# A change to a kernel

A Trainium2 kernel in raw Bass. Each change is traced through the code before it is run; then its result is given, and at the end why.

## The inputs

From the reference program:

~~~python
kernel_name = 'mk_gnn_preln_d4_gnn_r32_c1ab6c'
~~~

The reference program's inputs, by name, type and shape:

~~~text
x: float32 [3125, 128]
src: int32 [103125]
dst: int32 [103125]
edge_type_8: int32 [103125]
L0_gnn_W_root: float32 [128, 128]
L0_gnn_W_rel: float32 [128, 128]
L0_gnn_b_rel: float32 [128]
L0_gnn_gamma: float32 [128]
L0_gnn_beta: float32 [128]
L1_gnn_W_self0: float32 [128, 128]
L1_gnn_W_neigh0: float32 [128, 128]
L1_gnn_b0: float32 [128]
L1_gnn_W_self1: float32 [128, 128]
L1_gnn_W_neigh1: float32 [128, 128]
L1_gnn_b1: float32 [128]
L2_gnn_W_src: float32 [128, 128]
L2_gnn_b_src: float32 [128]
L2_gnn_W_dst: float32 [128, 128]
L2_gnn_b_dst: float32 [128]
L2_gnn_att: float32 [8, 16]
L2_gnn_bias_out: float32 [128]
L2_gnn_ln_gamma: float32 [128]
L2_gnn_ln_beta: float32 [128]
L3_gnn_w1: float32 [8, 128, 128]
L3_gnn_sl1: float32 [128, 128]
L3_gnn_b1: float32 [128]
L3_gnn_w2: float32 [8, 128, 128]
L3_gnn_sl2: float32 [128, 128]
L3_gnn_b2: float32 [128]
~~~

## The kernel

This version passes the check below. Parts that the changes do not touch are left out, as marked.

~~~python
from contextlib import ExitStack
import concourse.bass as bass
from concourse import mybir
F32 = mybir.dt.float32
I32 = mybir.dt.int32
ALU = mybir.AluOpType
ACT = mybir.ActivationFunctionType
AX = mybir.AxisListType
ENG = mybir.EngineType
P = 128
N = 3125
E = 103125
NT = -(-N // P)
NP = NT * P
LAST = N - (NT - 1) * P
ET = -(-E // P)
U = 13
IT = ET // U
BATCHES = ((0, 3), (3, 7), (7, 10), (10, U))
SPAN = ((0, 7), (7, U))
W = 4096 + P
R = 8
HEADS = 8
HD = P // HEADS
NCH = 8
CH = NP // NCH
EPS = 1e-5
BIG = 1e30
LEAD = 4
assert ET % U == 0 and ET * P >= E and CH * 4 <= 2048
class Lane:
    def __init__(self, eng, sem):
        self.eng, self.sem, self.n = eng, sem, 0
    def after(self, *marks):
        if self.n:
            self.eng.wait_ge(self.sem, self.n)
        for sem, n in marks:
            self.eng.wait_ge(sem, n)
        return self.eng
    def need(self, *marks):
        for sem, n in marks:
            self.eng.wait_ge(sem, n)
        return self.eng
    def did(self, ins):
        ins.then_inc(self.sem, 1)
        self.n += 1
        return (self.sem, self.n)
    def now(self):
        return (self.sem, self.n)
class Dma:
    def __init__(self, sem):
        self.sem, self.n = sem, 0
    def did(self, ins):
        ins.then_inc(self.sem, 16)
        self.n += 16
        return (self.sem, self.n)
    def now(self):
        return (self.sem, self.n)
def build(nc, a, out):
    with ExitStack() as ctx:
        def sem(name):
            return ctx.enter_context(nc.semaphore(name))
        def sb(name, shape, dt=F32):
            return ctx.enter_context(nc.sbuf_tensor(name, shape, dt))
        V = Lane(nc.vector, sem("s_dve"))
        A = Lane(nc.scalar, sem("s_act"))
        T = Lane(nc.tensor, sem("s_pe"))
        G = Lane(nc.gpsimd, sem("s_pool"))
        hot_n, mm_n, add_n = sem("s_onehot"), sem("s_product"), sem("s_added")
        tr_n, trc_n, rl_n, lk_n = sem("s_hotT"), sem("s_hotT_copied"), sem("s_relu"), sem("s_leaky")
        lg_n, lgc_n = sem("s_logits"), sem("s_logits_copied")
        s_row = [sem(f"s_row{k}") for k in range(U)]
        s_win = [sem(f"s_win{k}") for k in range(U)]
        s_save = [sem(f"s_save{g}") for g in range(len(BATCHES))]
        s_lgout = sem("s_logits_out")
        s_lp = [sem("s_probA"), sem("s_probB")]
        s_xe = [sem("s_rowsA"), sem("s_rowsB")]
        msg_n, pb_n = sem("s_msg"), sem("s_pbc")
        cnt = {}
        START = 16
        for s in (s_lgout, *s_save, *s_row, *s_win, *s_lp, *s_xe):
            cnt[s] = 0
        for s in (hot_n, mm_n, add_n, tr_n, trc_n, rl_n, lk_n, lg_n, lgc_n, msg_n, pb_n):
            nc.vector.sem_inc(s, START)
            cnt[s] = START
        X = sb("X", [P, NT, P])
        H = sb("H", [P, NT, P])
        HT = sb("HT", [P, NP])
        B1 = sb("B1", [P, NT, P])
        B1T = B1[:, :, :].rearrange("p t d -> p (t d)")
        invdeg = sb("invdeg", [P, NP])
        acc = sb("acc", [P, 2, W])
        buffers = sb("edge_buffers", [P, 4, U, P])
        rows = buffers[:, 0]
        hot = buffers[:, 1]
        win = buffers[:, 2]
        pbc = buffers[:, 3]
        hotT = pbc
        srcs = sb("srcs", [P, ET + U], I32)
        relidx = sb("relidx", [P, ET + U], I32)
        rel = sb("rel", [P, ET + U])
        d0 = sb("d0", [P, ET + U + 1], I32)
        d0row = sb("d0row", [1, IT + 1, 16], I32)
        iota_i = sb("iota_i", [P, P], I32)
        iota = sb("iota", [P, P])
        ident = sb("ident", [P, P])
        ones = sb("ones", [P, P])
        Wt = {n: sb("w_" + n, [P, P]) for n in ("L0_rel", "L0_root", "L1_s0", "L1_n0", "L1_s1", "L1_n1",
                                                "L3_sl1", "L3_sl2")}
        wrel = sb("wrel", [P, R, P])
        bcol = {n: sb("c_" + n, [P, 1]) for n in ("L0_b_rel", "L0_gamma", "L0_beta", "L2_att")}
        bfull = {n: sb("f_" + n, [P, P]) for n in ("L1_b0", "L1_b1", "L3_b1", "L3_b2", "L2_bias_out",
                                                   "L2_ln_gamma", "L2_ln_beta")}
        w_sd = sb("w_sd", [P, 2 * P])
        b_sd = sb("b_sd", [P, 2 * P])
        attm = sb("attm", [P, HEADS])
        st = {n: sb("st_" + n, [P, NT]) for n in ("sum", "mean", "var", "sd", "rstd")}
        st["sd8"] = sb("st_rden", [P, NT, HEADS])
        bn = {n: sb("bn_" + n, [P, 1]) for n in ("sum", "mean", "ss", "var", "sd", "rstd", "scale")}
        rl = sb("rl", [P, 3, P])
        lk = sb("lk", [P, 3, P])
        lgs = sb("lgs", [P, U * HEADS])
        prob = sb("prob", [P, U, HEADS])
        lg = sb("lg", [P, ET, HEADS])
        fst = sb("fst", [P, ET])
        lst = sb("lst", [P, ET])
        dstr = {n: sb("dstr_" + n, [P, ET], I32) for n in ("own", "prev", "next")}
        car = sb("car", [P, 2 * HEADS])
        cs = sb("cs", [HEADS, 4, P])
        pb = [ctx.enter_context(nc.psum_tensor(f"bank{i}", [P, 512], F32)) for i in range(8)]
        stage = [b[:, 0:R, :] for b in (rows, hot, win, pbc)]
        def dram(name, shape):
            return nc.dram_tensor(name, shape, F32, kind="Internal").ap()
        tabs = [dram(f"tab{i}", [NP, P]) for i in range(3)]
        xs_t, xd_t = dram("xs_t", [NP, P]), dram("xd_t", [W, P])
        rel_t = dram("rel_t", [R * NP, P])
        xs_e = dram("xs_e", [IT, P, U, P])
        lg_e = dram("lg_e", [ET * P, HEADS])
        pr_e = dram("pr_e", [ET * P, HEADS])
        s_in = Dma(sem("s_in"))
        s_x = Dma(sem("s_x"))
        s_par = Dma(sem("s_par"))
        mz = V.did(V.after().memset(X[:, NT - 1, :], 0.0))
        mz2 = V.did(V.after().memset(srcs[:, ET:ET + U], 0))
        V.did(V.after().memset(rel[:, ET:ET + U], 0.0))
        V.did(V.after().memset(relidx[:, ET:ET + U], 0))
        d0z = V.did(V.after().memset(d0[:, ET:ET + U + 1], 0))
        onz = V.did(V.after().memset(ones[:, :], 1.0))
        nc.sync.wait_ge(*mz)
        s_x.did(nc.sync.dma_start(X[:, 0:NT - 1, :], a["x"][0:(NT - 1) * P, :].rearrange("(t p) d -> p t d", p=P)))
        s_x.did(nc.sync.dma_start(X[0:LAST, NT - 1, :], a["x"][(NT - 1) * P:N, :]))
        typ = B1T[:, 0:ET].bitcast(I32)
        dcol = B1T[:, ET:2 * ET].bitcast(I32)
        nc.sync.wait_ge(*d0z)
        s_in.did(nc.sync.dma_start(srcs[:, 0:ET], a["src_col"]))
        s_in.did(nc.sync.dma_start(typ, a["type_col"]))
        s_in.did(nc.sync.dma_start(dcol, a["dst_col"]))
# ... lines 158 to 161 left out
               "L1_s1": a["L1_gnn_W_self1"], "L1_n1": a["L1_gnn_W_neigh1"]}
        wraw = {n: win[:, j, :] for j, n in enumerate(raw)}
        for n, src in raw.items():
            s_par.did(nc.sync.dma_start(wraw[n], src))
        for dst, k in ((Wt["L0_rel"], "L0_gnn_W_rel"), (Wt["L0_root"], "L0_gnn_W_root"),
                       (w_sd[:, 0:P], "L2_gnn_W_src"), (w_sd[:, P:2 * P], "L2_gnn_W_dst"),
                       (Wt["L3_sl1"], "L3_gnn_sl1"), (Wt["L3_sl2"], "L3_gnn_sl2")):
            s_par.did(nc.sync.dma_start(dst[:, :], a[k]))
        s_par.did(nc.sync.dma_start(wrel[:, :, :], a["L3_gnn_w1"].rearrange("r d e -> d r e")))
        for n, k in (("L0_b_rel", "L0_gnn_b_rel"), ("L0_gamma", "L0_gnn_gamma"), ("L0_beta", "L0_gnn_beta")):
            s_par.did(nc.sync.dma_start(bcol[n][:, :], a[k].rearrange("(d a) -> d a", a=1)))
        s_par.did(nc.sync.dma_start(bcol["L2_att"][:, :], a["L2_gnn_att"].rearrange("h (c a) -> (h c) a", a=1)))
        for dst, k in ((bfull["L1_b0"], "L1_gnn_b0"), (bfull["L1_b1"], "L1_gnn_b1"),
                       (bfull["L3_b1"], "L3_gnn_b1"), (bfull["L3_b2"], "L3_gnn_b2"),
                       (b_sd[:, 0:P], "L2_gnn_b_src"), (b_sd[:, P:2 * P], "L2_gnn_b_dst"),
                       (bfull["L2_bias_out"], "L2_gnn_bias_out"), (bfull["L2_ln_gamma"], "L2_gnn_ln_gamma"),
                       (bfull["L2_ln_beta"], "L2_gnn_ln_beta")):
            s_par.did(nc.sync.dma_start(dst[:, :], a[k].rearrange("(a d) -> a d", a=1).to_broadcast([P, P])))
        G.did(G.after().memset(ident[:, :], 0.0))
        idn = G.did(G.after().affine_select(out=ident[:, :], in_=ident[:, :], compare_op=ALU.not_equal, fill=1.0,
                                            base=0, pattern=[[-1, P]], channel_multiplier=1))
        io = G.did(G.after().iota(iota_i[:, :], pattern=[[1, P]], base=0, channel_multiplier=0))
        G.did(G.after().memset(attm[:, :], 1.0))
        G.did(G.after().affine_select(out=attm[:, :], in_=attm[:, :], compare_op=ALU.is_ge, fill=0.0,
                                      base=0, pattern=[[-HD, HEADS]], channel_multiplier=1))
        am = G.did(G.after().affine_select(out=attm[:, :], in_=attm[:, :], compare_op=ALU.is_ge, fill=0.0,
                                           base=HD - 1, pattern=[[HD, HEADS]], channel_multiplier=-1))
        V.did(V.after(io).tensor_copy(iota[:, :], iota_i[:, :]))
        V.did(V.after(s_in.now()).scalar_tensor_tensor(out=relidx[:, 0:ET], in0=typ, scalar=float(NP),
                                                       in1=srcs[:, 0:ET], op0=ALU.mult, op1=ALU.add))
        tabled = V.did(V.after().tensor_tensor(rel[:, 0:ET], dcol, d0[:, 0:ET], ALU.subtract))
        V.did(V.after().tensor_copy(d0row[0:1, :, 0:U], d0[0:1, 0:ET + U].rearrange("p (i k) -> p i k", k=U)))
        tabled = V.now()
        V.did(V.after(am, s_par.now()).tensor_scalar(attm[:, :], attm[:, :], bcol["L2_att"][:, 0:1], None, ALU.mult))
        V.did(V.after().tensor_tensor(fst[:, :], dstr["own"][:, :], dstr["prev"][:, :], ALU.not_equal))
        V.did(V.after().tensor_tensor(lst[:, :], dstr["own"][:, :], dstr["next"][:, :], ALU.not_equal))
        T.need(idn, s_par.now())
        for j, n in enumerate(raw):
            tw = T.did(nc.tensor.transpose(pb[4][:, j * P:(j + 1) * P], wraw[n], ident[:, :]))
        A.need(tw)
        for j, n in enumerate(raw):
            A.did(nc.scalar.activation(Wt[n][:, :], pb[4][:, j * P:(j + 1) * P], ACT.Copy))
        wt_ready = A.now()
        last_evac = {b: wt_ready for b in (4, 5, 6, 7)}
        rot = [0]
        def groups(per_bank=4):
            for g in range(0, NT, per_bank):
                b = 4 + rot[0] % 4
                rot[0] += 1
                yield b, list(range(g, min(g + per_bank, NT)))
        def turn(src_tiles, evac, *marks):
            T.need(*marks)
            for b, tiles in groups():
                T.need(last_evac[b])
                for j, t in enumerate(tiles):
                    m = T.did(nc.tensor.transpose(pb[b][:, j * P:(j + 1) * P], src_tiles(t), ident[:, :]))
                last_evac[b] = evac(pb[b][:, 0:len(tiles) * P], tiles, m)
        def product(terms, evac, *marks, per_bank=4):
            T.need(*marks)
            for b, tiles in groups(per_bank):
                T.need(last_evac[b])
                w = 512 // per_bank
                for j, t in enumerate(tiles):
                    for n, (lhs, rhs) in enumerate(terms):
                        m = nc.tensor.matmul(pb[b][:, j * w:(j + 1) * w], lhs[:, t * P:(t + 1) * P], rhs,
                                             start=(n == 0), stop=(n == len(terms) - 1))
                    m = T.did(m)
                last_evac[b] = evac(pb[b][:, 0:len(tiles) * w], tiles, m)
        def tiles_of(arr, tiles):
            return arr[:, tiles[0]:tiles[-1] + 1, :].rearrange("p t d -> p (t d)")
        def cols_of(arr, tiles):
            return arr[:, tiles[0] * P:(tiles[-1] + 1) * P]
        def to(dst, view, func=ACT.Copy):
            def evac(ps, tiles, m):
                A.need(m)
                return A.did(nc.scalar.activation(view(dst, tiles), ps, func))
            return evac
        def add_to_x(ps, tiles, m):
            V.after(m)
            xv = tiles_of(X, tiles)
            return V.did(nc.vector.tensor_tensor(xv, xv, ps, ALU.add))
        def plus_row(dst, row, then=None):
            def evac(ps, tiles, m):
                V.after(m)
                w = row.shape[1]
                rb = row[:, :].unsqueeze(1).to_broadcast([P, len(tiles), w])
                m = V.did(nc.vector.tensor_tensor(dst[:, tiles[0]:tiles[-1] + 1, :],
                                                  ps.rearrange("p (t d) -> p t d", d=w), rb, ALU.add))
                return then(tiles, m) if then else m
            return evac
        def plus_own(ps, tiles, m):
            V.after(m)
            m = V.did(nc.vector.tensor_tensor(tiles_of(H, tiles), ps, tiles_of(B1, tiles), ALU.add))
            A.did(A.after(m).activation(tiles_of(H, tiles), tiles_of(H, tiles), ACT.Relu))
            return m
        def bc(col):
            return col.unsqueeze(2).to_broadcast([P, NT, P])
        def normalise(src, dst):
            V.did(V.after().tensor_reduce(st["sum"][:, :], src[:, :, :], AX.X, ALU.add))
            V.did(V.after().tensor_scalar(st["mean"][:, :], st["sum"][:, :], 1.0 / P, None, ALU.mult))
            m = V.did(V.after().tensor_tensor(dst[:, :, :], src[:, :, :], bc(st["mean"][:, :]), ALU.subtract))
            m = A.did(A.after(m).activation(B1[:, :, :], dst[:, :, :], ACT.Square))
            V.did(V.after(m).tensor_reduce(st["var"][:, :], B1[:, :, :], AX.X, ALU.add))
            m = V.did(V.after().tensor_scalar(st["var"][:, :], st["var"][:, :], 1.0 / P, EPS, ALU.mult, ALU.add))
            m = A.did(A.after(m).activation(st["sd"][:, :], st["var"][:, :], ACT.Sqrt))
            return V.did(V.after(m).reciprocal(st["rstd"][:, :], st["sd"][:, :]))
        def pre_norm():
            normalise(X, H)
            return V.did(V.after().scalar_tensor_tensor(out=H[:, :, :], in0=H[:, :, :], scalar=0.0,
                                                        in1=bc(st["rstd"][:, :]), op0=ALU.max, op1=ALU.mult))
        s_tab = Dma(sem("s_tab"))
        def write_table(tab, src, mark):
            nc.sync.wait_ge(*mark)
            return s_tab.did(nc.sync.dma_start(tab.rearrange("(t p) d -> p t d", p=P), src[:, :, :]))
        def batch_of(k):
            return next(b for b, (lo, hi) in enumerate(BATCHES) if lo <= k < hi)
        def one_hot(k, col):
            return nc.vector.tensor_scalar(hot[:, k, :], iota[:, :], rel[:, bass.ds(col, 1)], None, ALU.is_equal)
        def first_hots():
            for k in range(LEAD):
                one_hot(k, k).then_inc(hot_n, 1)
        def clear_acc(n):
            ins = V.after().memset(acc[:, 0:n, 0:NP + P], 0.0)
            ins.then_inc(add_n, 1)
            cnt[add_n] += 1
        def first_nodes(eng, tile):
            row = d0row[0:1, tile // U, 0:U]
            return nc.values_load_multi_w_load_instructions(row, engines=(eng,), min_val=0, max_val=N)[1]
        def add_window(k, i, first, base, mmbase, n):
            nc.vector.wait_ge(mm_n, mmbase + i * U + (k + 1))
            nc.vector.wait_ge(add_n, base + i * U + k)
            av = acc[:, 0:n, bass.ds(first, P)]
            pv = pb[k % 4][:, 0:n * P].rearrange("p (a w) -> p a w", a=n)
            nc.vector.tensor_tensor(av, av, pv, ALU.add).then_inc(add_n, 1)
        def bank_free(k, i, base):
            nc.tensor.wait_ge(add_n, base + i * U + (k - 3 if k else 0))
        def gather_rows(table, index):
            for t in range(ET):
                k = t % U
                if t >= U:
                    nc.gpsimd.wait_ge(mm_n, cnt[mm_n] + t - U + 1)
                nc.gpsimd.indirect_dma_start(
                    rows[:, k, :], None, table[:, :],
                    bass.IndirectOffsetOnAxis(ap=index[:, t:t + 1], axis=0)).then_inc(s_row[k], 16)
        def edge_sum(table, index, ready, with_degree=False, beside=None):
            n = 2 if with_degree else 1
            clear_acc(n)
            nc.gpsimd.wait_ge(*tabled)
            nc.gpsimd.wait_ge(*ready)
            nc.gpsimd.wait_ge(mm_n, cnt[mm_n])
            gather_rows(table, index)
            V.after()
            first_hots()
            if beside:
                beside()
            base = {s: cnt[s] for s in (hot_n, mm_n, add_n, *s_row)}
            for i in range(IT):
                first = first_nodes(ENG.DVE, i * U)
                for k in range(U):
                    nc.tensor.wait_ge(hot_n, base[hot_n] + i * U + (k + 1))
                    bank_free(k, i, base[add_n])
                    nc.tensor.wait_ge(s_row[k], base[s_row[k]] + i * 16 + 16)
                    m = nc.tensor.matmul(pb[k % 4][:, 0:P], rows[:, k, :], hot[:, k, :], start=True, stop=True)
                    if with_degree:
                        m = nc.tensor.matmul(pb[k % 4][:, P:2 * P], ones[:, :], hot[:, k, :], start=True, stop=True)
                    m.then_inc(mm_n, 1)
                    one_hot((k + LEAD) % U, i * U + (k + LEAD)).then_inc(hot_n, 1)
                    add_window(k, i, first[k], base[add_n], base[mm_n], n)
            cnt[hot_n] += ET + LEAD
            cnt[mm_n] += ET
            cnt[add_n] += ET
            for s in s_row:
                cnt[s] += 16 * IT
            V.need((add_n, cnt[add_n]), (hot_n, cnt[hot_n]))
            return (add_n, cnt[add_n])
        AT = acc[:, 0, 0:NP]
        DG = acc[:, 1, 0:NP]
        V.need(s_x.now())
        h = pre_norm()
        tab = write_table(tabs[0], H, h)
        turn(lambda t: H[:, t, :], to(HT, cols_of), h)
        summed = edge_sum(tabs[0], srcs, tab, with_degree=True)
        for c in range(NCH):
            b = 4 + c % 4
            T.need(last_evac[b], A.now(), summed)
# ... lines 347 to 354 left out
        V.did(V.after().tensor_scalar(bn["mean"][:, :], bn["sum"][:, :], 1.0 / N, None, ALU.mult))
        m = V.did(V.after().tensor_scalar(B1T[:, :], B1T[:, :], bn["mean"][:, 0:1], None, ALU.subtract))
# ... lines 357 to 360 left out
        V.did(V.after(m).reciprocal(bn["rstd"][:, :], bn["sd"][:, :]))
        m = V.did(V.after().tensor_tensor(bn["scale"][:, :], bn["rstd"][:, :], bcol["L0_gamma"][:, :], ALU.mult))
        m = A.did(A.after(m).activation(HT[:, :], B1T[:, :], ACT.Relu, bias=bcol["L0_beta"][:, 0:1],
                                        scale=bn["scale"][:, 0:1]))
        turn(lambda t: HT[:, t * P:(t + 1) * P], add_to_x, m)
        h = pre_norm()
        A.need(T.now())
        tab = write_table(tabs[1], H, h)
        turn(lambda t: H[:, t, :], to(HT, cols_of), h)
        def own1():
            product([(HT, Wt["L1_s0"][:, :])], plus_row(B1, bfull["L1_b0"]), A.now())
            V.did(V.after().tensor_scalar(invdeg[:, :], DG, 1.0, None, ALU.max))
            V.did(V.after().reciprocal(invdeg[:, :], invdeg[:, :]))
        edge_sum(tabs[1], srcs, tab, beside=own1)
        m = V.did(V.after().tensor_tensor(AT, AT, invdeg[:, :], ALU.mult))
        V.need(tab)
        product([(AT, Wt["L1_n0"][:, :])], plus_own, m)
        tab = write_table(tabs[2], H, A.now())
        A.need(T.now())
        turn(lambda t: H[:, t, :], to(HT, cols_of), A.now())
        V.need(T.now())
        def own2():
            product([(HT, Wt["L1_s1"][:, :])], add_to_x, A.now())
            V.did(V.after().tensor_tensor(X[:, :, :], X[:, :, :],
                                          bfull["L1_b1"][:, :].unsqueeze(1).to_broadcast([P, NT, P]), ALU.add))
        edge_sum(tabs[2], srcs, tab, beside=own2)
        m = V.did(V.after().tensor_tensor(AT, AT, invdeg[:, :], ALU.mult))
        product([(AT, Wt["L1_n1"][:, :])], add_to_x, m)
        V.need(tab)
        h = pre_norm()
        A.need(T.now())
        turn(lambda t: H[:, t, :], to(HT, cols_of), h)
        both = acc[:, :, :].rearrange("p a w -> p (a w)")[:, 0:NT * 2 * P].rearrange("p (t d) -> p t d", d=2 * P)
        V.need(T.now())
        product([(HT, w_sd[:, :])], plus_row(both, b_sd), A.now(), per_bank=2)
        nc.sync.wait_ge(*V.now())
        s_tab.did(nc.sync.dma_start(xs_t.rearrange("(t p) d -> p t d", p=P), both[:, :, 0:P]))
        t2 = s_tab.did(nc.sync.dma_start(xd_t[0:NP, :].rearrange("(t p) d -> p t d", p=P), both[:, :, P:2 * P]))
        for q, s in enumerate((*s_save, s_lgout)):
            lo, hi = q * P // (len(s_save) + 1), (q + 1) * P // (len(s_save) + 1)
            nc.sync.dma_start(xd_t[NP + lo:NP + hi, :], ones[lo:hi, :]).then_inc(s, 16)
            cnt[s] += 16
            nc.sync.wait_ge(s, cnt[s])
        tab = s_tab.now()
        TS = [k % 2 for k in range(U - 1)] + [2]
        TB = [(0, 1, 5)[s] for s in TS]
        EB = [(2, 3, 6)[s] for s in TS]
        def load_window(k, tile):
            first = nc.sync.value_load(d0[0:1, bass.ds(tile, 1)], min_val=0, max_val=N)
            return nc.sync.dma_start(win[:, k, :], xd_t[bass.ds(first, P), :])
        nc.gpsimd.wait_ge(*tab)
        nc.sync.wait_ge(*tab)
        nc.sync.wait_ge(mm_n, cnt[mm_n])
        nc.gpsimd.wait_ge(mm_n, cnt[mm_n])
        nc.tensor.wait_ge(*A.now())
        with nc.allow_non_contiguous_dma(reason="window rows"):
            for k in range(U):
                load_window(k, k).then_inc(s_win[k], 16)
                cnt[s_win[k]] += 16
        V.after()
        first_hots()
        V.did(V.after(T.now()).tensor_tensor(H[:, :, :], H[:, :, :],
                                             bfull["L2_bias_out"][:, :].unsqueeze(1).to_broadcast([P, NT, P]), ALU.add))
        base = dict(cnt)
        A.after()
        def turn_hot(k):
            nc.tensor.transpose(pb[TB[k]][:, 0:P], hot[:, k, :], ident[:, :]).then_inc(tr_n, 1)
        def copy_hot(k):
            nc.scalar.activation(hotT[:, k, :], pb[TB[k]][:, 0:P], ACT.Copy).then_inc(trc_n, 1)
        for k in (0, 1):
            nc.tensor.wait_ge(hot_n, base[hot_n] + k + 1)
            turn_hot(k)
        nc.scalar.wait_ge(tr_n, base[tr_n] + 1)
        copy_hot(0)
        for t in range(ET):
            k = t % U
            b = batch_of(k)
            if t >= U and k == BATCHES[b][0]:
                nc.gpsimd.wait_ge(s_save[b], cnt[s_save[b]] + (t // U) * 16)
            nc.gpsimd.indirect_dma_start(
                rows[:, k, :], None, xs_t[:, :],
                bass.IndirectOffsetOnAxis(ap=srcs[:, t:t + 1], axis=0)).then_inc(s_row[k], 16)
        for i in range(IT):
            n0 = i * U
            first = first_nodes(ENG.SP, n0 + U)
            for lo, hi in BATCHES:
                nc.sync.wait_ge(mm_n, base[mm_n] + n0 + hi)
                for k in range(lo, hi):
                    nc.sync.dma_start(win[:, k, :], xd_t[bass.ds(first[k], P), :]).then_inc(s_win[k], 16)
            nc.sync.wait_ge(lgc_n, base[lgc_n] + i + 1)
            nc.sync.dma_start(lg_e.rearrange("(t p) h -> p t h", p=P)[:, bass.ds(n0, U), :],
                              lgs[:, :].rearrange("p (k h) -> p k h", k=U)).then_inc(s_lgout, 16)
            def logits(j):
                nc.tensor.wait_ge(lk_n, base[lk_n] + n0 + (j + 1))
                nc.tensor.matmul(pb[4][:, j * HEADS:(j + 1) * HEADS], lk[:, TS[j], :], attm[:, :],
                                 start=True, stop=True).then_inc(lg_n, 1)
            for k in range(U):
                nc.tensor.wait_ge(hot_n, base[hot_n] + n0 + (k + 3))
                nc.tensor.wait_ge(trc_n, base[trc_n] + n0 + (k + 1))
                turn_hot((k + 2) % U)
                nc.scalar.wait_ge(tr_n, base[tr_n] + n0 + (k + 2))
                copy_hot((k + 1) % U)
                nc.tensor.wait_ge(s_win[k], base[s_win[k]] + i * 16)
                nc.tensor.wait_ge(lk_n, base[lk_n] + n0 + (k - 1))
                nc.tensor.matmul(pb[EB[k]][:, 0:P], win[:, k, :], hotT[:, k, :], start=True, stop=False)
                nc.tensor.wait_ge(s_row[k], base[s_row[k]] + i * 16 + 16)
                nc.tensor.matmul(pb[EB[k]][:, 0:P], rows[:, k, :], ident[:, :], start=False,
                                 stop=True).then_inc(mm_n, 1)
                nc.scalar.wait_ge(mm_n, base[mm_n] + n0 + (k + 1))
                nc.scalar.wait_ge(lk_n, base[lk_n] + n0 + (k - 1))
                nc.scalar.activation(rl[:, TS[k], :], pb[EB[k]][:, 0:P], ACT.Relu, scale=0.8).then_inc(rl_n, 1)
                g = batch_of(k)
                lo, hi = BATCHES[g]
                if k == hi - 1:
                    nc.scalar.dma_start(xs_e[bass.ds(i, 1), :, lo:hi, :].rearrange("i p k d -> (i p) (k d)"),
                                        rows[:, lo:hi, :].rearrange("p k d -> p (k d)")).then_inc(s_save[g], 16)
                nc.vector.wait_ge(tr_n, base[tr_n] + n0 + (k + 1))
                one_hot((k + LEAD) % U, n0 + (k + LEAD)).then_inc(hot_n, 1)
                nc.vector.wait_ge(rl_n, base[rl_n] + n0 + (k + 1))
                nc.vector.wait_ge(lg_n, base[lg_n] + n0 + (k - 1 if k > 1 else 0))
                nc.vector.scalar_tensor_tensor(out=lk[:, TS[k], :], in0=pb[EB[k]][:, 0:P], scalar=0.2,
                                               in1=rl[:, TS[k], :], op0=ALU.mult, op1=ALU.add).then_inc(lk_n, 1)
                if k == 2:
                    nc.tensor.wait_ge(lgc_n, base[lgc_n] + i)
                if k > 1:
                    logits(k - 2)
            logits(U - 2)
            logits(U - 1)
            nc.scalar.wait_ge(lg_n, base[lg_n] + n0 + U)
            nc.scalar.wait_ge(s_lgout, base[s_lgout] + i * 16)
            nc.scalar.activation(lgs[:, :], pb[4][:, 0:U * HEADS], ACT.Copy).then_inc(lgc_n, 1)
        for s in (mm_n, trc_n, rl_n, lk_n, lg_n):
            cnt[s] += ET
# ... lines 494 to 511 left out
        def scan(v, f, heads, backward):
            turned = slice(None, None, -1) if backward else slice(None)
            fs = f[:, turned]
            for vs in [v[:, turned, h] for h in range(HEADS)] if heads else [v[:, turned]]:
                V.did(V.after().tensor_tensor_scan(vs, fs, vs, -BIG, ALU.add, ALU.max))
            V.did(V.after().tensor_tensor_scan(fs, fs, fs, 0.0, ALU.min, ALU.min))
# ... lines 518 to 563 left out
        def load_edges(g, it):
            lo, hi = SPAN[g]
            nc.sync.dma_start(rows[:, lo:hi, :].rearrange("p k d -> p (k d)"),
                              xs_e[bass.ds(it, 1), :, lo:hi, :].rearrange("i p k d -> (i p) (k d)")
                              ).then_inc(s_xe[g], 16)
            nc.sync.dma_start(prob[:, lo:hi, :],
                              pr_e.rearrange("(t p) h -> p t h", p=P)[:, bass.ds(it * U + lo, hi - lo), :]
                              ).then_inc(s_lp[g], 16)
# ... lines 572 to 578 left out
        def attend(i, load_next):
# ... lines 580 to 594 left out
            for k in range(U):
                if k in (0, 3):
# ... lines 597 to 600 left out
                    nc.scalar.wait_ge(s_lp[ga], base[s_lp[ga]] + i * 16)
                    nc.scalar.wait_ge(mm_n, base[mm_n] + i * U + (hi - U))
                    nc.scalar.activation(pbc[:, lo:hi, :].rearrange("p k (h c) -> p (k h) c", c=HD), pg,
                                         ACT.Copy).then_inc(pb_n, 1)
                nc.tensor.wait_ge(hot_n, base[hot_n] + i * U + (k + 1))
                bank_free(k, i, base[add_n])
                if k in (0, SPAN[1][0]):
                    g = int(k > 0)
                    nc.tensor.wait_ge(msg_n, base[msg_n] + i * 2 + (g + 1))
                    nc.tensor.wait_ge(pb_n, base[pb_n] + i * 2 + (g + 1))
                nc.tensor.matmul(pb[k % 4][:, 0:P], win[:, k, :], hot[:, k, :], start=True, stop=True)
                nc.tensor.matmul(pb[k % 4][:, P:2 * P], pbc[:, k, :], hot[:, k, :], start=True,
                                 stop=True).then_inc(mm_n, 1)
                one_hot((k + LEAD) % U, i * U + (k + LEAD)).then_inc(hot_n, 1)
                add_window(k, i, first[k], base[add_n], base[mm_n], 2)
        for i in range(IT):
# ... lines 617 to 627 left out
        done = (add_n, cnt[add_n])
        def to_rden(ps, tiles, m):
            V.after(m)
            d = ps.rearrange("p (t h c) -> p t h c", h=HEADS, c=HD)[:, :, :, 0]
            r8 = rden[:, tiles[0]:tiles[-1] + 1, :]
            V.did(nc.vector.tensor_scalar(r8, d, 1e-30, None, ALU.max))
            return V.did(V.after().reciprocal(r8, r8))
        def weigh(ps, tiles, m):
            V.after(m)
            k = len(tiles) * HEADS
            b1, hv = tiles_of(B1, tiles), tiles_of(H, tiles)
            rb = rden[:, tiles[0]:tiles[-1] + 1, :].rearrange("p t h -> p (t h)").unsqueeze(2).to_broadcast([P, k, HD])
            m = V.did(nc.vector.tensor_tensor(b1.rearrange("p (k c) -> p k c", c=HD),
                                              ps.rearrange("p (k c) -> p k c", c=HD), rb, ALU.mult))
            V.did(V.after().tensor_tensor(hv, hv, b1, ALU.add))
            return m
        turn(lambda t: DG[:, t * P:(t + 1) * P], to_rden, done)
        turn(lambda t: AT[:, t * P:(t + 1) * P], weigh, done)
        def bcr(n):
            return bfull[n][:, :].unsqueeze(1).to_broadcast([P, NT, P])
# ... lines 648 to 656 left out
        s_rt = [Dma(sem(f"s_rtab{j}")) for j in range(len(stage))]
        wload = s_par.now()
        def relation_tables(*marks):
            T.need(*marks)
            for t in range(NT):
                sl = t % len(stage)
                for half in (0, 1):
                    b = 4 + 2 * (t % 2) + half
                    T.need(last_evac[b])
                    m = T.did(nc.tensor.matmul(pb[b][:, :], HT[:, t * P:(t + 1) * P],
                                               wrel[:, 4 * half:4 * half + 4, :].rearrange("d r e -> d (r e)"),
                                               start=True, stop=True))
                    dst = stage[sl][:, 4 * half:4 * half + 4, :].rearrange("p r e -> p (r e)")
                    if half == 0:
                        A.need(m, s_rt[sl].now())
                        last_evac[b] = ma = A.did(nc.scalar.activation(dst, pb[b][:, :], ACT.Copy))
                    else:
                        V.need(m, s_rt[sl].now())
                        last_evac[b] = mv = V.did(nc.vector.tensor_copy(dst, pb[b][:, :]))
                nc.sync.wait_ge(*ma)
                nc.sync.wait_ge(*mv)
                s_rt[sl].did(nc.sync.dma_start(
                    rel_t.rearrange("(r t p) e -> t p r e", r=R, p=P)[t], stage[sl]))
            for s in s_rt[1:]:
                nc.gpsimd.wait_ge(*s.now())
            V.need(s_rt[1].now())
            return s_rt[0].now()
        V.need((hot_n, cnt[hot_n]))
        ready = relation_tables(A.now(), s_par.now())
        wused = T.now()
        nc.sync.wait_ge(*wused)
        w2 = s_par.did(nc.sync.dma_start(wrel[:, :, :], a["L3_gnn_w2"].rearrange("r d e -> d r e")))
        def own_into_b1(w, bias):
            return lambda: product([(HT, Wt[w][:, :])], plus_row(B1, bfull[bias]), A.now())
        m = edge_sum(rel_t, relidx, ready, beside=own_into_b1("L3_sl1", "L3_b1"))
        turn(lambda t: AT[:, t * P:(t + 1) * P], plus_own, m)
        A.need(T.now())
        turn(lambda t: H[:, t, :], to(HT, cols_of), A.now())
        A.need((mm_n, cnt[mm_n]))
        V.need((mm_n, cnt[mm_n]), T.now())
        ready = relation_tables(A.now(), w2)
        m = edge_sum(rel_t, relidx, ready, beside=own_into_b1("L3_sl2", "L3_b2"))
        def relu_to_x(ps, tiles, m):
            V.after(m)
            b1, xv = tiles_of(B1, tiles), tiles_of(X, tiles)
            m = V.did(nc.vector.tensor_tensor(b1, ps, b1, ALU.add))
            V.did(V.after().scalar_tensor_tensor(out=xv, in0=b1, scalar=0.0, in1=xv, op0=ALU.max, op1=ALU.add))
            return m
        turn(lambda t: AT[:, t * P:(t + 1) * P], relu_to_x, m)
        nc.sync.wait_ge(*V.now())
        s_out = Dma(sem("s_out"))
        s_out.did(nc.sync.dma_start(out[0:(NT - 1) * P, :].rearrange("(t p) d -> p t d", p=P), X[:, 0:NT - 1, :]))
        s_out.did(nc.sync.dma_start(out[(NT - 1) * P:N, :], X[0:LAST, NT - 1, :]))
        nc.sync.wait_ge(*s_out.now())
def kernel(**inputs):
    import numpy as np
    import concourse.bacc as bacc
    from concourse.bass_utils import run_bass_kernel_spmd
    pad = ET * P - E
    src, dst, typ = (np.ascontiguousarray(inputs[n]) for n in ("src", "dst", "edge_type_8"))
    src = np.concatenate([src, np.zeros(pad, src.dtype)])
    typ = np.concatenate([typ, np.zeros(pad, typ.dtype)])
    dst = np.concatenate([dst, np.full(pad, N, dst.dtype)])
# ... lines 720 to 731 left out
    aps = {n: nc.dram_tensor("in_" + n, v.shape, mybir.dt.from_np(v.dtype), kind="ExternalInput").ap()
           for n, v in arrays.items()}
    out = nc.dram_tensor("out", (N, P), F32, kind="ExternalOutput").ap()
# ... lines 735 to 738 left out
~~~

## The check

Each version is built for the chip and then run in the instruction-level simulator with its race detector on. The run must end, and the outputs must be finite and agree with the reference within bounds. A version can fail by a data race, a semaphore race, a deadlock, NaN or inf, wrong values, a read of memory that it has not written, or a refusal by the build. The simulator fills memory that was never written with NaN and refuses most reads of bytes that still belong to an earlier tile.

## Change 1, to the kernel above

~~~diff
--- before.py
+++ after.py
@@ -27,6 +27,9 @@
 EPS = 1e-5
 BIG = 1e30
 LEAD = 4
+STRIDE = 512 - P
+BANKS = 8
+LASTFIRST = NP - P
 assert ET % U == 0 and ET * P >= E and CH * 4 <= 2048
 class Lane:
     def __init__(self, eng, sem):
@@ -70,17 +73,19 @@
         tr_n, trc_n, rl_n, lk_n = sem("s_hotT"), sem("s_hotT_copied"), sem("s_relu"), sem("s_leaky")
         lg_n, lgc_n = sem("s_logits"), sem("s_logits_copied")
         s_row = [sem(f"s_row{k}") for k in range(U)]
+        s_odd = [sem(f"s_oddrow{k}") for k in range(U)]
         s_win = [sem(f"s_win{k}") for k in range(U)]
         s_save = [sem(f"s_save{g}") for g in range(len(BATCHES))]
         s_lgout = sem("s_logits_out")
         s_lp = [sem("s_probA"), sem("s_probB")]
         s_xe = [sem("s_rowsA"), sem("s_rowsB")]
         msg_n, pb_n = sem("s_msg"), sem("s_pbc")
+        hots_n, summed_n = sem("s_round_hots"), sem("s_tile_summed")
         cnt = {}
         START = 16
-        for s in (s_lgout, *s_save, *s_row, *s_win, *s_lp, *s_xe):
+        for s in (s_lgout, *s_save, *s_row, *s_odd, *s_win, *s_lp, *s_xe):
             cnt[s] = 0
-        for s in (hot_n, mm_n, add_n, tr_n, trc_n, rl_n, lk_n, lg_n, lgc_n, msg_n, pb_n):
+        for s in (hot_n, mm_n, add_n, tr_n, trc_n, rl_n, lk_n, lg_n, lgc_n, msg_n, pb_n, hots_n, summed_n):
             nc.vector.sem_inc(s, START)
             cnt[s] = START
         X = sb("X", [P, NT, P])
@@ -101,15 +106,18 @@
         rel = sb("rel", [P, ET + U])
         d0 = sb("d0", [P, ET + U + 1], I32)
         d0row = sb("d0row", [1, IT + 1, 16], I32)
+        offrow = sb("offrow", [1, IT + 1, 16], I32)
         iota_i = sb("iota_i", [P, P], I32)
         iota = sb("iota", [P, P])
         ident = sb("ident", [P, P])
         ones = sb("ones", [P, P])
+        zeros = sb("zeros", [P, 512], mybir.dt.bfloat16)
         Wt = {n: sb("w_" + n, [P, P]) for n in ("L0_rel", "L0_root", "L1_s0", "L1_n0", "L1_s1", "L1_n1",
                                                 "L3_sl1", "L3_sl2")}
         wrel = sb("wrel", [P, R, P])
-        bcol = {n: sb("c_" + n, [P, 1]) for n in ("L0_b_rel", "L0_gamma", "L0_beta", "L2_att")}
-        bfull = {n: sb("f_" + n, [P, P]) for n in ("L1_b0", "L1_b1", "L3_b1", "L3_b2", "L2_bias_out",
+        bcol = {n: sb("c_" + n, [P, 1]) for n in ("L0_b_rel", "L0_gamma", "L0_beta", "L2_att",
+                                                    "L3_b1", "L3_b2")}
+        bfull = {n: sb("f_" + n, [P, P]) for n in ("L1_b0", "L1_b1", "L2_bias_out",
                                                    "L2_ln_gamma", "L2_ln_beta")}
         w_sd = sb("w_sd", [P, 2 * P])
         b_sd = sb("b_sd", [P, 2 * P])
@@ -127,7 +135,9 @@
         dstr = {n: sb("dstr_" + n, [P, ET], I32) for n in ("own", "prev", "next")}
         car = sb("car", [P, 2 * HEADS])
         cs = sb("cs", [HEADS, 4, P])
-        pb = [ctx.enter_context(nc.psum_tensor(f"bank{i}", [P, 512], F32)) for i in range(8)]
+        sums = ctx.enter_context(nc.psum_tensor("sums", [P, BANKS * 512], F32))
+        pb = [sums[:, i * 512:(i + 1) * 512] for i in range(BANKS)]
+        bank = sums[:, :].rearrange("p (j c) -> p j c", c=512)
         stage = [b[:, 0:R, :] for b in (rows, hot, win, pbc)]
         def dram(name, shape):
             return nc.dram_tensor(name, shape, F32, kind="Internal").ap()
@@ -145,6 +155,7 @@
         V.did(V.after().memset(rel[:, ET:ET + U], 0.0))
         V.did(V.after().memset(relidx[:, ET:ET + U], 0))
         d0z = V.did(V.after().memset(d0[:, ET:ET + U + 1], 0))
+        V.did(V.after().memset(zeros[:, :], 0.0))
         onz = V.did(V.after().memset(ones[:, :], 1.0))
         nc.sync.wait_ge(*mz)
         s_x.did(nc.sync.dma_start(X[:, 0:NT - 1, :], a["x"][0:(NT - 1) * P, :].rearrange("(t p) d -> p t d", p=P)))
@@ -168,11 +179,11 @@
                        (Wt["L3_sl1"], "L3_gnn_sl1"), (Wt["L3_sl2"], "L3_gnn_sl2")):
             s_par.did(nc.sync.dma_start(dst[:, :], a[k]))
         s_par.did(nc.sync.dma_start(wrel[:, :, :], a["L3_gnn_w1"].rearrange("r d e -> d r e")))
-        for n, k in (("L0_b_rel", "L0_gnn_b_rel"), ("L0_gamma", "L0_gnn_gamma"), ("L0_beta", "L0_gnn_beta")):
+        for n, k in (("L0_b_rel", "L0_gnn_b_rel"), ("L0_gamma", "L0_gnn_gamma"), ("L0_beta", "L0_gnn_beta"),
+                     ("L3_b1", "L3_gnn_b1"), ("L3_b2", "L3_gnn_b2")):
             s_par.did(nc.sync.dma_start(bcol[n][:, :], a[k].rearrange("(d a) -> d a", a=1)))
         s_par.did(nc.sync.dma_start(bcol["L2_att"][:, :], a["L2_gnn_att"].rearrange("h (c a) -> (h c) a", a=1)))
         for dst, k in ((bfull["L1_b0"], "L1_gnn_b0"), (bfull["L1_b1"], "L1_gnn_b1"),
-                       (bfull["L3_b1"], "L3_gnn_b1"), (bfull["L3_b2"], "L3_gnn_b2"),
                        (b_sd[:, 0:P], "L2_gnn_b_src"), (b_sd[:, P:2 * P], "L2_gnn_b_dst"),
                        (bfull["L2_bias_out"], "L2_gnn_bias_out"), (bfull["L2_ln_gamma"], "L2_gnn_ln_gamma"),
                        (bfull["L2_ln_beta"], "L2_gnn_ln_beta")):
@@ -189,9 +200,18 @@
         V.did(V.after(io).tensor_copy(iota[:, :], iota_i[:, :]))
         V.did(V.after(s_in.now()).scalar_tensor_tensor(out=relidx[:, 0:ET], in0=typ, scalar=float(NP),
                                                        in1=srcs[:, 0:ET], op0=ALU.mult, op1=ALU.add))
+        V.did(V.after().tensor_scalar(d0[:, 0:ET], d0[:, 0:ET], float(LASTFIRST), None, ALU.min))
         tabled = V.did(V.after().tensor_tensor(rel[:, 0:ET], dcol, d0[:, 0:ET], ALU.subtract))
         V.did(V.after().tensor_copy(d0row[0:1, :, 0:U], d0[0:1, 0:ET + U].rearrange("p (i k) -> p i k", k=U)))
         tabled = V.now()
+        off = B1T[0:1, 2 * ET:3 * ET + U]
+        V.did(V.after().tensor_scalar(off, d0[0:1, 0:ET + U], float(STRIDE), None, ALU.is_ge))
+        for j in range(2, BANKS):
+            V.did(V.after().scalar_tensor_tensor(out=off, in0=d0[0:1, 0:ET + U], scalar=float(j * STRIDE),
+                                                 in1=off, op0=ALU.is_ge, op1=ALU.add))
+        V.did(V.after().scalar_tensor_tensor(out=off, in0=off, scalar=float(P),
+                                             in1=d0[0:1, 0:ET + U], op0=ALU.mult, op1=ALU.add))
+        placed = V.did(V.after().tensor_copy(offrow[0:1, :, 0:U], off.rearrange("p (i k) -> p i k", k=U)))
         V.did(V.after(am, s_par.now()).tensor_scalar(attm[:, :], attm[:, :], bcol["L2_att"][:, 0:1], None, ALU.mult))
         V.did(V.after().tensor_tensor(fst[:, :], dstr["own"][:, :], dstr["prev"][:, :], ALU.not_equal))
         V.did(V.after().tensor_tensor(lst[:, :], dstr["own"][:, :], dstr["next"][:, :], ALU.not_equal))
@@ -334,6 +354,92 @@
                 cnt[s] += 16 * IT
             V.need((add_n, cnt[add_n]), (hot_n, cnt[hot_n]))
             return (add_n, cnt[add_n])
+        def slot(t):
+            return (rows if t % (2 * U) < U else win)[:, t % U, :]
+        def slot_sem(t):
+            return (s_row if t % (2 * U) < U else s_odd)[t % U]
+        def round_hots(i):
+            return (hot, pbc)[i % 2]
+        def zeros_into_banks(start, stop):
+            for j in range(BANKS):
+                m = nc.tensor.matmul(pb[j], zeros[:, 0:P], zeros[:, :], start=start, stop=stop)
+            return T.did(m)
+        def clear_banks():
+            T.need(A.now(), V.now())
+            return zeros_into_banks(start=True, stop=False)
+        def sum_in_banks(table, index, ready):
+            hots0, summed0 = cnt[hots_n], cnt[summed_n]
+            got0 = {s: cnt[s] for s in (*s_row, *s_odd)}
+            def gather_rows_of_tiles():
+                nc.gpsimd.wait_ge(*tabled)
+                nc.gpsimd.wait_ge(*ready)
+                nc.gpsimd.wait_ge(mm_n, cnt[mm_n])
+                for t in range(ET):
+                    nc.gpsimd.wait_ge(summed_n, summed0 + max(0, t - 2 * U + 1))
+                    nc.gpsimd.indirect_dma_start(
+                        slot(t), None, table[:, :],
+                        bass.IndirectOffsetOnAxis(ap=index[:, t:t + 1], axis=0)).then_inc(slot_sem(t), 16)
+            def compare_rounds():
+                nc.vector.wait_ge(mm_n, cnt[mm_n])
+                nc.vector.wait_ge(summed_n, summed0)
+                for i in range(IT):
+                    if i > 1:
+                        nc.vector.wait_ge(summed_n, summed0 + (i - 1) * U)
+                    nc.vector.tensor_tensor(round_hots(i)[:, :, :], iota[:, :].unsqueeze(1).to_broadcast([P, U, P]),
+                                            rel[:, i * U:(i + 1) * U].unsqueeze(2).to_broadcast([P, U, P]),
+                                            ALU.is_equal).then_inc(hots_n, 1)
+            def places(i):
+                return nc.values_load_multi_w_load_instructions(
+                    offrow[0:1, i, 0:U], engines=(ENG.PE,), min_val=0, max_val=BANKS * 512 - P,
+                    skip_runtime_bounds_check_because="clamped on the chip")[1]
+            def add_tiles():
+                nc.tensor.wait_ge(*placed)
+                place = places(0)
+                for i in range(IT):
+                    nc.tensor.wait_ge(hots_n, hots0 + i + 1)
+                    for k in range(U):
+                        t = i * U + k
+                        nc.tensor.wait_ge(slot_sem(t), got0[slot_sem(t)] + 16 * (t // (2 * U) + 1))
+                        nc.tensor.matmul(sums[:, bass.ds(place[k], P)], slot(t), round_hots(i)[:, k, :],
+                                         start=False, stop=False).then_inc(summed_n, 1)
+                    if i < IT - 1:
+                        place = places(i + 1)
+            gather_rows_of_tiles()
+            compare_rounds()
+            add_tiles()
+            closed = zeros_into_banks(start=False, stop=True)
+            cnt[hots_n] += IT
+            cnt[summed_n] += ET
+            for s in (*s_row, *s_odd):
+                cnt[s] += 16 * (IT // 2)
+            return closed
+        def mean_of_banks(done, j):
+            lo = j * STRIDE
+            w = STRIDE if j < BANKS - 1 else 512
+            av = AT[:, lo:lo + w]
+            m = A.did(A.after(done).activation(av, pb[j][:, 0:w], ACT.Copy))
+            V.after(m)
+            if j:
+                head = AT[:, lo:lo + P]
+                V.did(nc.vector.tensor_tensor(head, head, pb[j - 1][:, STRIDE:512], ALU.add))
+                V.after()
+            return V.did(nc.vector.tensor_tensor(av, av, invdeg[:, lo:lo + w], ALU.mult))
+        def own_into_banks(w):
+            clear_banks()
+            for j in range(BANKS):
+                lo = j * STRIDE
+                n = STRIDE if j < BANKS - 1 else 512
+                nc.tensor.matmul(pb[j][:, 0:n], Wt[w][:, :], HT[:, lo:lo + n], start=False, stop=False)
+        def relu_of_banks(dst, bias, done):
+            b = bcol[bias][:, 0:1]
+            head = dst[:, STRIDE:BANKS * STRIDE].rearrange("p (j c) -> p j c", c=STRIDE)[:, :, 0:P]
+            A.did(A.after(done).activation(head, bank[:, 0:BANKS - 1, STRIDE:512], ACT.Identity, bias=b))
+            A.did(nc.scalar.activation(dst[:, 0:P], pb[0][:, 0:P], ACT.Relu, bias=b))
+            mid = dst[:, 0:(BANKS - 1) * STRIDE].rearrange("p (j c) -> p j c", c=STRIDE)[:, :, P:STRIDE]
+            A.did(nc.scalar.activation(mid, bank[:, 0:BANKS - 1, P:STRIDE], ACT.Relu, bias=b))
+            t = A.did(nc.scalar.activation(dst[:, (BANKS - 1) * STRIDE + P:NP], pb[BANKS - 1][:, P:512], ACT.Relu, bias=b))
+            m = V.did(V.after(t).tensor_tensor(head, head, bank[:, 1:BANKS, 0:P], ALU.add))
+            return A.did(A.after(m).activation(head, head, ACT.Relu))
         AT = acc[:, 0, 0:NP]
         DG = acc[:, 1, 0:NP]
         V.need(s_x.now())
@@ -367,25 +473,32 @@
         A.need(T.now())
         tab = write_table(tabs[1], H, h)
         turn(lambda t: H[:, t, :], to(HT, cols_of), h)
-        def own1():
-            product([(HT, Wt["L1_s0"][:, :])], plus_row(B1, bfull["L1_b0"]), A.now())
-            V.did(V.after().tensor_scalar(invdeg[:, :], DG, 1.0, None, ALU.max))
-            V.did(V.after().reciprocal(invdeg[:, :], invdeg[:, :]))
-        edge_sum(tabs[1], srcs, tab, beside=own1)
-        m = V.did(V.after().tensor_tensor(AT, AT, invdeg[:, :], ALU.mult))
+        clear_banks()
+        V.did(V.after().tensor_scalar(invdeg[:, :], DG, 1.0, None, ALU.max))
+        V.did(V.after().reciprocal(invdeg[:, :], invdeg[:, :]))
+        done = sum_in_banks(tabs[1], srcs, tab)
         V.need(tab)
-        product([(AT, Wt["L1_n0"][:, :])], plus_own, m)
+        for j in range(BANKS):
+            mean = mean_of_banks(done, j)
+        for b in (4, 5, 6, 7):
+            last_evac[b] = mean
+        def relu_rows(tiles, m):
+            A.did(A.after(m).activation(tiles_of(H, tiles), tiles_of(H, tiles), ACT.Relu))
+            return m
+        product([(AT, Wt["L1_n0"][:, :]), (HT, Wt["L1_s0"][:, :])], plus_row(H, bfull["L1_b0"], relu_rows), mean)
         tab = write_table(tabs[2], H, A.now())
         A.need(T.now())
         turn(lambda t: H[:, t, :], to(HT, cols_of), A.now())
         V.need(T.now())
-        def own2():
-            product([(HT, Wt["L1_s1"][:, :])], add_to_x, A.now())
-            V.did(V.after().tensor_tensor(X[:, :, :], X[:, :, :],
-                                          bfull["L1_b1"][:, :].unsqueeze(1).to_broadcast([P, NT, P]), ALU.add))
-        edge_sum(tabs[2], srcs, tab, beside=own2)
-        m = V.did(V.after().tensor_tensor(AT, AT, invdeg[:, :], ALU.mult))
-        product([(AT, Wt["L1_n1"][:, :])], add_to_x, m)
+        clear_banks()
+        V.did(V.after().tensor_tensor(X[:, :, :], X[:, :, :],
+                                      bfull["L1_b1"][:, :].unsqueeze(1).to_broadcast([P, NT, P]), ALU.add))
+        done = sum_in_banks(tabs[2], srcs, tab)
+        for j in range(BANKS):
+            mean = mean_of_banks(done, j)
+        for b in (4, 5, 6, 7):
+            last_evac[b] = mean
+        product([(AT, Wt["L1_n1"][:, :]), (HT, Wt["L1_s1"][:, :])], add_to_x, mean)
         V.need(tab)
         h = pre_norm()
         A.need(T.now())
@@ -410,8 +523,8 @@
             return nc.sync.dma_start(win[:, k, :], xd_t[bass.ds(first, P), :])
         nc.gpsimd.wait_ge(*tab)
         nc.sync.wait_ge(*tab)
-        nc.sync.wait_ge(mm_n, cnt[mm_n])
-        nc.gpsimd.wait_ge(mm_n, cnt[mm_n])
+        nc.sync.wait_ge(summed_n, cnt[summed_n])
+        nc.gpsimd.wait_ge(summed_n, cnt[summed_n])
         nc.tensor.wait_ge(*A.now())
         with nc.allow_non_contiguous_dma(reason="window rows"):
             for k in range(U):
@@ -679,30 +792,29 @@
                     rel_t.rearrange("(r t p) e -> t p r e", r=R, p=P)[t], stage[sl]))
             for s in s_rt[1:]:
                 nc.gpsimd.wait_ge(*s.now())
-            V.need(s_rt[1].now())
+            V.need(s_rt[1].now(), s_rt[3].now())
             return s_rt[0].now()
         V.need((hot_n, cnt[hot_n]))
         ready = relation_tables(A.now(), s_par.now())
         wused = T.now()
         nc.sync.wait_ge(*wused)
         w2 = s_par.did(nc.sync.dma_start(wrel[:, :, :], a["L3_gnn_w2"].rearrange("r d e -> d r e")))
-        def own_into_b1(w, bias):
-            return lambda: product([(HT, Wt[w][:, :])], plus_row(B1, bfull[bias]), A.now())
-        m = edge_sum(rel_t, relidx, ready, beside=own_into_b1("L3_sl1", "L3_b1"))
-        turn(lambda t: AT[:, t * P:(t + 1) * P], plus_own, m)
-        A.need(T.now())
-        turn(lambda t: H[:, t, :], to(HT, cols_of), A.now())
-        A.need((mm_n, cnt[mm_n]))
-        V.need((mm_n, cnt[mm_n]), T.now())
-        ready = relation_tables(A.now(), w2)
-        m = edge_sum(rel_t, relidx, ready, beside=own_into_b1("L3_sl2", "L3_b2"))
-        def relu_to_x(ps, tiles, m):
-            V.after(m)
-            b1, xv = tiles_of(B1, tiles), tiles_of(X, tiles)
-            m = V.did(nc.vector.tensor_tensor(b1, ps, b1, ALU.add))
-            V.did(V.after().scalar_tensor_tensor(out=xv, in0=b1, scalar=0.0, in1=xv, op0=ALU.max, op1=ALU.add))
-            return m
-        turn(lambda t: AT[:, t * P:(t + 1) * P], relu_to_x, m)
+        own_into_banks("L3_sl1")
+        done = sum_in_banks(rel_t, relidx, ready)
+        m = relu_of_banks(HT, "L3_b1", done)
+        for b in (4, 5, 6, 7):
+            last_evac[b] = m
+        T.need(V.now())
+        V.need((summed_n, cnt[summed_n]))
+        A.need((summed_n, cnt[summed_n]))
+        ready = relation_tables(m, w2)
+        own_into_banks("L3_sl2")
+        done = sum_in_banks(rel_t, relidx, ready)
+        m = relu_of_banks(B1T, "L3_b2", done)
+        for b in (4, 5, 6, 7):
+            last_evac[b] = m
+        T.need(V.now())
+        turn(lambda t: B1T[:, t * P:(t + 1) * P], add_to_x, m)
         nc.sync.wait_ge(*V.now())
         s_out = Dma(sem("s_out"))
         s_out.did(nc.sync.dma_start(out[0:(NT - 1) * P, :].rearrange("(t p) d -> p t d", p=P), X[:, 0:NT - 1, :]))
~~~

### Trace

1. Hunks in order.
 - Constants STRIDE=384, BANKS=8, LASTFIRST=3072.
 - Semaphores `s_odd[13]`, `hots_n`, `summed_n`.
 - Buffers `offrow` and `zeros` (bf16); two `bcol` columns replace two `bfull` rows.
 - One PSUM tensor `sums` with `pb` as slices and `bank` as a 3-D view.
 - `zeros` memset; bias loads moved to `bcol`.
 - `d0` clamped; `off`/`offrow` computed in B1T columns 1612 to 2430.
 - New helpers `sum_in_banks`, `mean_of_banks`, `own_into_banks`, `relu_of_banks`.
 - L1's two sums rewritten; L2's entry waits moved to `summed_n`; L3 rewritten; `V.need` gains `s_rt[3]`.

2. Geometry. NT=25, NP=3200, ET=806, IT=62. 7*384+512=3200, so the banks cover all nodes. `off` is d0+128*min(7, d0//384).
 - d0=383 gives 383, ending at 511 in bank 0. d0=384 gives 512, the start of bank 1.
 - d0=3072 counts 7 thresholds and gives 3968, ending at 4096.
 No 128-wide window crosses a bank. The clamp only lowers a start; its window then reaches 3200, and padding dst 3125 gives rel 53. `rel` and `d0row` are computed after the clamp, so L0 and L2 see the same starts.

3. Does `off` overwrite `typ` or `dcol`? They hold B1T columns 0 to 1611; `off` starts at 1612 and has 819=63*13 values, matching `offrow[0:1, :, 0:U]`. Each op is preceded by `V.after()`. The f32 integers are small and exact. PE reads after `nc.tensor.wait_ge(*placed)`. The lines loading `d0` are left out; the old `rel` read already stood behind the same `s_in` wait.

4. Space, in bytes per partition.
 - X, H, HT, B1, invdeg 64000; acc 33792; edge buffers 26624; srcs, relidx, rel, d0 13108; d0row 4032.
 - iota_i, iota, ident, ones 2048; Wt 4096; wrel 4096; bcol and bfull 3600; w_sd and b_sd 2048.
 - attm, st, bn 1360; rl and lk 3072; lgs and prob 832; lg 25792; fst and lst 6448; dstr 9672; car and cs 2112.
 The sum is about 206730. The change adds 4032+1024+8-1024=4040, giving about 210770 of about 212,800 usable. Rounding small tensors to 32 bytes adds perhaps 600. It fits on the printed allocations; any allocation in left-out lines is unseen.

5. Gather slots. t=0..12 use `rows`/`s_row`, t=13..25 use `win`/`s_odd`.
 - t=26 waits for summed0+1, meaning tile 0's matmul has finished; PE then waits got0+32.
 - The last, t=805, is round 61, k=12, in `win`: trip 805//26+1=31, hence got0+496, matching `cnt[s] += 16 * (IT // 2)`.
 Each slot has one DMA in flight per semaphore, so no later gather can satisfy an earlier wait.

6. One-hot rounds. Round 0 writes `hot` and round 1 `pbc`; round 2 waits summed0+13, when round 0's reads are done. Round 61 waits 60*13, covering round 59, the previous user of `pbc`. PE waits hots0+i+1. Could the first round overwrite L0's live `hot`? `nc.vector.wait_ge(mm_n, cnt[mm_n])` closes it. `win` held raw weights read by setup transposes; gpsimd waits on L0's `mm_n`, and the Trainium skill states that matmuls complete in program order.

7. Accumulation. `zeros_into_banks(start=True...)` writes all 512 columns of every bank, setting all written bits; later matmuls use start=False and add. The closing zero matmuls add zero. No start=True intervenes between clear and close: L3's own products run with start=False. Overlapping dynamic windows are on one in-order engine. Both operands of the zero matmuls are bf16, and of the others both fp32.

8. Is the clear ordered behind every PSUM reader? `T.need(A.now(), V.now())` covers the lane counts. For L1, `T.need(last_evac[b], A.now(), summed)` already made PE wait on `add_n`; for L3 the turns with `done` do. `zeros` is a V write covered by the same wait.

9. `mean_of_banks`. A copies bank j; V, after that copy, reads bank j-1's tail. A may already be in bank j+1 or later, never back in j-1, so no bank is shared. AT slices are disjoint. The node sum is bank j head plus bank j-1 tail, then invdeg. Products wait `mean`, and all of banks 4 to 7 are marked with it. HT is current because PE waited for its evacuation in `clear_banks`. H's rewrite stands behind `V.need(tab)`, and the in-place Relu is followed by `write_table(..., A.now())`.

10. `relu_of_banks`. `head` is dst[384:3072] as 7 by 384, first 128: shape [P,7,128], equal to `bank[:, 0:7, 384:512]`. `mid` is [P,7,256]; the last piece is 2816 to 3200 against 384 columns of bank 7. All columns are written once. V adds bank heads 1 to 7 after `t`, then Relu runs after V. The tensor_tensor has only one PSUM input. `Wt.T @ HT` is feature-major, so the per-partition bias is right. ScalarE multi-bank reads are allowed: the Trainium skill's advanced details page says one instruction may read several banks.

11. Removed waits. The old `mm_n` waits before the second `relation_tables` become `summed_n` on A and V, guarding stage buffers; PE's wait on every gather also orders the rewrite of `rel_t`. `hot` and `pbc` are stages 1 and 3, and `V.need(s_rt[1].now(), s_rt[3].now())` covers both for compare; gpsimd waits stages 1 to 3 plus `ready`, covering `rows` and `win`. In L2, `first_hots` rewrites `hot` of round 60: V has passed `done` through the mean. `hotT` is written by A, also past `done`. The sync window loads wait `summed_n`.

12. Cycles. gpsimd needs only past tiles; V needs round i-2; PE needs both. No cycle appears. Is the dynamic matmul destination refused? Its window is 128 fp32 in one bank by the values of step 2; the Trainium skill does not say whether a builder objects to a register-held bank. PE holds 13 place values per round, reloaded after their last use.

13. Weighing: no race, count error or wrong value was found. The riskiest new access is `sums[:, bass.ds(place[k], P)]`, closed by the capped threshold count and `placed`. Remaining doubt is builder acceptance and about 2 KB of spare space. A pass is forecast.

Verdict before the run: it passes the check (chance of passing: 80 in 100).

### Result

The version passed the check. It also gave the right result on a Trainium2 chip.

## Why change 1 passed

A near version failed with a data race:

~~~text
PsumBankConflict: PSUM bank conflict (core 0): DVE READ(sums) and the earlier Activation READ(sums) both use PSUM bank 1, partitions 0-31, and nothing orders them: the earlier instruction is Activation instruction #2160 and engine DVE is only synchronized with Activation instructions through #2158.
Prior Instruction I-102364 : ACT Activation out=[dt.float32@HT_set+128:[[3200, 128], [384, 7], [1, 256]]] in=[dt.float32@sums_set+128:[[4096, 128], [512, 7], [1, 256]], dt.float32@c_L3_b1_set:[[1, 128], [1, 1]], 1, 0] func=ActivationFunctionType.Relu  update:S[s_act]++1
[cut]
~~~

From that version to this one:

~~~diff
--- before.py
+++ after.py
@@ -434,10 +434,10 @@
             b = bcol[bias][:, 0:1]
             head = dst[:, STRIDE:BANKS * STRIDE].rearrange("p (j c) -> p j c", c=STRIDE)[:, :, 0:P]
-            t = A.did(A.after(done).activation(head, bank[:, 0:BANKS - 1, STRIDE:512], ACT.Identity, bias=b))
-            m = V.did(V.after(t).tensor_tensor(head, head, bank[:, 1:BANKS, 0:P], ALU.add))
+            A.did(A.after(done).activation(head, bank[:, 0:BANKS - 1, STRIDE:512], ACT.Identity, bias=b))
             A.did(nc.scalar.activation(dst[:, 0:P], pb[0][:, 0:P], ACT.Relu, bias=b))
             mid = dst[:, 0:(BANKS - 1) * STRIDE].rearrange("p (j c) -> p j c", c=STRIDE)[:, :, P:STRIDE]
             A.did(nc.scalar.activation(mid, bank[:, 0:BANKS - 1, P:STRIDE], ACT.Relu, bias=b))
-            A.did(nc.scalar.activation(dst[:, (BANKS - 1) * STRIDE + P:NP], pb[BANKS - 1][:, P:512], ACT.Relu, bias=b))
+            t = A.did(nc.scalar.activation(dst[:, (BANKS - 1) * STRIDE + P:NP], pb[BANKS - 1][:, P:512], ACT.Relu, bias=b))
+            m = V.did(V.after(t).tensor_tensor(head, head, bank[:, 1:BANKS, 0:P], ALU.add))
             return A.did(A.after(m).activation(head, head, ACT.Relu))
         AT = acc[:, 0, 0:NP]
~~~

The easiest place to break is `relu_of_banks`. ScalarE reads banks 0 to 6 for `mid` and bank 7 in the last piece, while VectorE's add reads `bank[:, 1:BANKS, 0:P]`, the heads of banks 1 to 7. The columns are disjoint but the banks are shared.

The near version took `t` from the Identity activation, so `V.after(t)` left the later Relu reads unordered with the add. Its message says so: DVE is synchronized only through Activation #2158, while #2160, whose output shape `[384, 7], [1, 256]` is the `mid` Relu, reads `sums` in bank 1. The last piece would meet the add in bank 7 as well; that pair is likely, not named.

Here `t` is the last of the four PSUM activations and `V.after(t)` follows it. The lane's count then covers all four reads. The closing Relu waits for the add and touches only SBUF.

The deciding rule is in the message and in the Trainium skill's PSUM page: two engines may not access one bank and quadrant at once, reads against reads and disjoint columns included. The page measured wrong data and error 1004 for such pairs on trn2. The near version on a chip: not run. This version gave the right result on a chip.

The trace in hindsight. The forecast was right. Step 10 met the deciding line, "V adds bank heads 1 to 7 after `t`", but did not say that `t` must be the last ScalarE read or that the two engines share banks 1 to 7. Step 9 made that bank check for `mean_of_banks`, and correctly.

Step 10's "All columns are written once" is false: the 7*128=896 head columns are written three times, by Identity, by the add and by the final Relu.

The space total recounts to 206732, plus 4040, or 210772 of about 212,800. The result settles the doubts over builder acceptance, spare space and the register-held matmul destination. Steps 3 and 4 leaned partly on lines left out.

To carry over. When a change lets ScalarE and VectorE both read the same PSUM banks, check that the cross-engine wait covers the last read of those banks by the other engine, even where the columns are disjoint.
